# A change to a kernel

A Trainium2 kernel in raw Bass. Each change is traced through the code before it is run; then its result is given, and at the end why.

## The inputs

From the reference program:

~~~python
kernel_name = 'mk_dlrm_tower_d1_rec_r8_1a981c'
~~~

The reference program's inputs, by name, type and shape:

~~~text
dense_ctx: float32 [2048, 16]
ids: int32 [2048, 40]
tbl_0: float32 [125000, 32]
tbl_1: float32 [1000, 32]
tbl_2: float32 [12500, 32]
tbl_3: float32 [12500, 32]
tbl_4: float32 [1000, 32]
tbl_5: float32 [12500, 32]
tbl_6: float32 [12500, 32]
tbl_7: float32 [12500, 32]
tbl_8: float32 [1000, 32]
tbl_9: float32 [1250, 32]
tbl_10: float32 [12500, 32]
tbl_11: float32 [1250, 32]
tbl_12: float32 [1250, 32]
tbl_13: float32 [12500, 32]
tbl_14: float32 [1250, 32]
tbl_15: float32 [125000, 32]
tbl_16: float32 [125000, 32]
tbl_17: float32 [1000, 32]
tbl_18: float32 [1000, 32]
tbl_19: float32 [1000, 32]
tbl_20: float32 [12500, 32]
tbl_21: float32 [1250, 32]
tbl_22: float32 [125000, 32]
tbl_23: float32 [12500, 32]
tbl_24: float32 [1250, 32]
tbl_25: float32 [125000, 32]
tbl_26: float32 [125000, 32]
tbl_27: float32 [1000, 32]
tbl_28: float32 [12500, 32]
tbl_29: float32 [1000, 32]
tbl_30: float32 [1000, 32]
tbl_31: float32 [1000, 32]
tbl_32: float32 [1250, 32]
tbl_33: float32 [1250, 32]
tbl_34: float32 [1000, 32]
tbl_35: float32 [1250, 32]
tbl_36: float32 [1250, 32]
tbl_37: float32 [12500, 32]
tbl_38: float32 [1000, 32]
tbl_39: float32 [1250, 32]
W_top1: float32 [796, 512]
b_top1: float32 [512]
W_top2: float32 [512, 256]
b_top2: float32 [256]
W_top3: float32 [256, 1]
L0_rec_W: float32 [780, 32, 32]
~~~

## The kernel

This version passes the check below.

~~~python
from contextlib import ExitStack
import numpy as np
import concourse.bass as bass
from concourse import mybir
P = 128
B = 2048
F = 40
D = 32
NS = 4
N = B // NS
NT = N // P
GS = P // D
NG = F // GS
OHG = 2
GG = NG - OHG
PV = 125
SLOT = 4
SPT = D // SLOT
STEPS = [(gs, gd) for gs in range(NG) for gd in range(gs + 1)]
ROW = [g * (g + 1) // 2 for g in range(NG + 1)]
OWN = [(3, 0, 0), (0, 1, 0), (0, 2, 0), (2, 3, 0), (1, 2, 1), (1, 3, 1)]
NJ = len(STEPS)
KT = (NJ + SPT - 1) // SPT
UNITS = [2 if gs != gd else 1 for gs, gd in STEPS]
UOFF = [sum(UNITS[:j]) for j in range(NJ + 1)]
NU = UOFF[-1]
LAST = NJ - 1
H1, H2 = 512, 256
RING = 3
PR = 4
WR = 5
WC = 4
NWC = (NJ + WC - 1) // WC
STAGES = 3
SR = 4
ZC = 3
OR = 5
DENSE = 16
SELW = D + (SPT - 1) * SLOT
ALU = mybir.AluOpType
ACT = mybir.ActivationFunctionType
F32, F32R, BF16, F16, I32 = (mybir.dt.float32, mybir.dt.float32r, mybir.dt.bfloat16, mybir.dt.float16,
                             mybir.dt.int32)
EARLY = 3
HOT_LEAD = 2
EARLY_TURN_AT = {2: 50}
def turn_at(s, j):
    table = FIRST_TURN_AT if is_first(s) else TURN_AT
    return next((g for g in table if table[g] == j), None)
def lookups_at(s, j, kts):
    spread = FIRST_LOOKUP_AT if is_first(s) else LOOKUP_AT
    return [(g, k) for g, (a, b) in enumerate(spread) for k in range(kts[g]) if a + k * (b - a) // kts[g] == j]
def is_first(s):
    return isinstance(s, int) and s == 0
def take_at(s, j):
    return next((g for g, (a, b) in enumerate(FIRST_LOOKUP_AT if is_first(s) else LOOKUP_AT) if b - 1 == j), None)
def nth(s, g):
    steps = [(step, 0, group) for group, step in FIRST_TURN_AT.items()]
    steps += [(step, 1, group) for group, step in EARLY_TURN_AT.items()]
    steps += [(b - 1, 1, group) for group, (a, b) in enumerate(FIRST_LOOKUP_AT)]
    order = [(slice_, group) for _, slice_, group in sorted(steps)]
    return EARLY + order.index((s, g)) if isinstance(s, int) and (s, g) in order else s * NG + g
FIRST_TURN_AT = {3: 0, 4: 5, 5: 10, 6: 16, 7: 23, 8: 30, 9: 38}
TURN_AT = {3: 0, 4: 2, 5: 8, 6: 16, 7: 22, 8: 28, 9: 32}
FIRST_LOOKUP_AT = [(24, 30), (31, 36)]
LOOKUP_AT = [(33, 41), (44, 49)]
MOVE_AT = {0: 47, 1: 50}
SPLIT_AT = {c: 8 + 2 * (c - KT) for c in range(KT, NWC)}
MLP_AT = [(3, 8), (9, 16), (17, 22), (23, 28), (29, 32), (41, 43), (43, 44)]
MLP_K = [KT] * (H1 // P) + [H1 // P] * (H2 // P) + [H2 // P]
NM = len(MLP_K)
ZCOPY_AT = 29
def mlp_at(j):
    return [(t, k) for t, (a, b) in enumerate(MLP_AT) for k in range(MLP_K[t])
            if a + k * (b - a) // MLP_K[t] == j]
def ring_slot(u):
    return 1 if u == NU - 1 else u % RING
def unit_before(u):
    return next(v for v in range(u - 1, -NU, -1) if ring_slot(v % NU) == ring_slot(u))
def stack_slot(g):
    return (g - 1) % (SR - 1) if g else SR - 1
def row_before(g):
    return next((back, r) for back, rows in ((0, range(g - 1, -1, -1)), (1, range(NG - 1, -1, -1)))
                for r in rows if stack_slot(r) == stack_slot(g))
def z_tile_done(j):
    return j // SPT if j % SPT == SPT - 1 or j == NJ - 1 else None
def build(nc, vocab, ids_oh, ids_g, ctxT, w_pairs, w1, w2, vecs, consts, tables, scratch,
          w_parts, out):
    kts = [vocab[g * GS] // PV for g in range(OHG)]
    KTM = max(kts)
    OHSTEPS = sum(kts)
    assert all(v == kts[i // GS] * PV for i, v in enumerate(vocab[:OHG * GS]))
    with ExitStack() as ctx:
        def sb(name, shape, dt):
            return ctx.enter_context(nc.sbuf_tensor(name, shape, dt))
        def sem(name):
            return ctx.enter_context(nc.semaphore(name))
        ring = ctx.enter_context(nc.psum_tensor("ring", [P, RING, 2, N], F32))
        zbank = ctx.enter_context(nc.psum_tensor("zbank", [P, N], F32))
        misc = ctx.enter_context(nc.psum_tensor("misc", [P, N], F32))
        wst = sb("wst", [P, WR, GS, P], F32R)
        stack = sb("stack", [P, SR, GS, N], F32R)
        ehi = sb("ehi", [P, N], F32R)
        elo = sb("elo", [P, N], F32R)
        w1s = sb("w1s", [P, KT, H1], F32)
        w2s = sb("w2s", [P, H1 // P, H2], F32)
        vec = sb("vec", [P, 8], F32)
        con = sb("con", [P, consts.shape[1]], F32)
        enat = sb("enat", [P, GG, NT, P], F32)
        eT = sb("eT", [P, NG, N], F32)
        enext = sb("enext", [P, OHG, N], F32)
        idx = sb("idx", [P, GG, NT, GS], I32)
        idraw = sb("idraw", [P, OHG * GS * B // P], I32)
        idhalf = sb("idhalf", [P, OHG * GS * B // P], F16)
        idb = sb("idb", [P, OHG, GS, N], F16)
        hot = sb("hot", [P, OR, GS, N], BF16)
        tsplit = [sb(f"tsplit{g}", [P, 3, GS, kts[g], D], BF16) for g in range(OHG)]
        prod = sb("prod", [P, PR, 2, N], F32)
        zcur = sb("zcur", [P, ZC, N], F32)
        zprev = sb("zprev", [P, KT, N], F32)
        def taken_to(g):
            return enext[:, g] if g < OHG else eT[:, g]
        h1 = sb("h1", [P, H1 // P, N], F32)
        h2 = sb("h2", [P, H2 // P, N], F32)
        yrow = sb("yrow", [1, N], F32)
        dense = sb("dense", [DENSE, N], F32)
        def stage(g):
            return h1[:].rearrange("p k n -> p (k n)")[0:PV, (g % 2) * GS * KTM * D:(g % 2 + 1) * GS * KTM * D]\
                .rearrange("p (f k d) -> p f k d", f=GS, d=D)
        def rest(g):
            return h2[:].rearrange("p k n -> p (k n)")[0:PV, 0:GS * KTM * D].rearrange("p (f k d) -> p f k d", f=GS, d=D)
        def w_raw(c):
            return w1s[0:w_rows(c), c % KT]
        def w_part(c, part):
            return prod[0:w_rows(c), c, part] if c < PR else zprev[0:w_rows(c), part * STAGES + (c - PR) % STAGES]
        def w_rows(c):
            return min(WC, NJ - c * WC) * D
        sel = con[:, 0:SELW]
        dsel = con[0:DENSE, SELW:SELW + GS * D]
        c0 = SELW + GS * D
        vcol = [con[:, c0 + g * KTM:c0 + (g + 1) * KTM] for g in range(OHG)]
        ident = con[:, c0 + OHG * KTM:c0 + OHG * KTM + P]
        b1c, b2c, w3c = vec[:, 0:4], vec[:, 4:6], vec[:, 6:8]
        idraw_in = sem("idraw_in")
        idhalf_ready = sem("idhalf_ready")
        idhalf_out = sem("idhalf_out")
        con_in = sem("con_in")
        vec_in = sem("vec_in")
        wraw_in = [sem(f"wraw_in{c}") for c in range(NWC)]
        w_hi = sem("w_hi")
        w_lo = sem("w_lo")
        w_out = [sem(f"w_out{c}") for c in range(NWC)]
        w_in = [sem(f"w_in{i}") for i in range(WR)]
        elo_ready = sem("elo_ready")
        elo_stacked = sem("elo_stacked")
        stack_in = [sem(f"stack_in{i}") for i in range(SR)]
        w1_in = sem("w1_in")
        w2_in = sem("w2_in")
        table_in = [sem(f"table_in{g}") for g in range(OHG)]
        part_hi = sem("part_hi")
        part_rest = sem("part_rest")
        part_mid = sem("part_mid")
        part_lo = sem("part_lo")
        idb_in = [sem(f"idb_in{g}") for g in range(OHG)]
        idx_in = [sem(f"idx_in{g}") for g in range(GG)]
        gathered = [sem(f"gathered{g}") for g in range(GG)]
        dense_in = sem("dense_in")
        hot_ready = sem("hot_ready")
        hot_used = sem("hot_used")
        turned = sem("turned")
        mlp_ready = sem("mlp_ready")
        et_ready = sem("et_ready")
        et_moved = sem("et_moved")
        ehi_stacked = sem("ehi_stacked")
        mlp_ev = sem("mlp_ev")
        u_ready = sem("u_ready")
        multiplied = sem("multiplied")
        reduced = sem("reduced")
        z_ev = sem("z_ev")
        z_moved = sem("z_moved")
        y_stored = sem("y_stored")
        pool_passed = sem("pool_passed")
        pe_passed = sem("pe_passed")
        def last_dst(t):
            return ring[:, t % RING, 0] if t else misc[:]
        block = ctx.enter_context(nc.Block())
        def stacks(s, g):
            per_slice = sum(stack_slot(r) == stack_slot(g) for r in range(NG))
            return 32 * (s * per_slice + sum(stack_slot(r) == stack_slot(g) for r in range(g + 1)))
        def wait_apart(eng, s, value, passed):
            eng.wait_ge(s, value)
            eng.sem_inc(passed, 1)
        @block.sync
        def _(sp):
            def load_raw(c):
                sp.dma_start(w_raw(c), w_pairs[c * WC * D:c * WC * D + w_rows(c)]).then_inc(wraw_in[c], 16)
            def load_ids_broadcast(s):
                for g in range(OHG):
                    src = scratch.rearrange("(g f s n) -> s g f n", g=OHG, f=GS, s=NS)[s, g]
                    sp.dma_start(idb[:, g], src.partition_broadcast(P)).then_inc(idb_in[g], 16)
            def load_indices(s, g):
                sp.wait_ge(gathered[g - OHG], s * (16 * NT * GS))
                sp.dma_start(idx[:, g - OHG], ids_g[s, :, g - OHG]).then_inc(idx_in[g - OHG], 16)
            def build_stack(s, g):
                slot = stack_slot(g)
                sp.wait_ge(ehi_stacked, nth(s, g) + 1)
                sp.dma_start(stack[D:2 * D, slot].bitcast(F32), stack[0:D, slot].bitcast(F32)).then_inc(stack_in[slot], 16)
                sp.wait_ge(elo_stacked, nth(s, g) + 1)
                sp.dma_start(stack[3 * D:4 * D, slot].bitcast(F32), stack[2 * D:3 * D, slot].bitcast(F32)).then_inc(stack_in[slot], 16)
            def slice_loads(s, last=False):
                if not last:
                    sp.wait_ge(hot_ready, s * OHSTEPS + OHSTEPS)
                    load_ids_broadcast(s + 1)
                    load_indices(s + 1, OHG)
                if not is_first(s):
                    sp.wait_ge(reduced, s * NU)
                    sp.dma_start(dense[:], ctxT[s]).then_inc(dense_in, 16)
                for j in range(NJ):
                    if is_first(s):
                        for c in SPLIT_AT:
                            if SPLIT_AT[c] == j:
                                store_parts(c)
                    g = turn_at(s, j)
                    if g is not None:
                        build_stack(s, g)
                        if not last:
                            load_indices(s + 1, g)
                    for g in EARLY_TURN_AT:
                        if EARLY_TURN_AT[g] == j and not last:
                            build_stack(s + 1, g)
                    g = take_at(s, j)
                    if g is not None and not last:
                        build_stack(s + 1, g)
                    if is_first(s) and j == max(SPLIT_AT.values()):
                        sp.wait_ge(w_lo, NWC)
                        sp.dma_start(w1s[:], w1).then_inc(w1_in, 16)
                        sp.dma_start(w2s[:], w2).then_inc(w2_in, 16)
            def store_parts(c):
                sp.wait_ge(w_lo, c + 1)
                for part in range(2):
                    n = w_rows(c) // D
                    sp.dma_start(w_parts[c * WC:c * WC + n, part], w_part(c, part)).then_inc(w_out[c], 16)
                if c + KT < NWC:
                    load_raw(c + KT)
            sp.dma_start(idraw[:], ids_oh).then_inc(idraw_in, 16)
            load_raw(0)
            load_raw(1)
            sp.wait_ge(idhalf_ready, 1)
            sp.dma_start(scratch.rearrange("(p n) -> p n", p=P), idhalf[:]).then_inc(idhalf_out, 16)
            sp.dma_start(idx[:, 0], ids_g[0, :, 0]).then_inc(idx_in[0], 16)
            sp.dma_start(con[:], consts).then_inc(con_in, 16)
            load_raw(2)
            load_raw(3)
            sp.wait_ge(idhalf_out, 16)
            load_ids_broadcast(0)
            for c in range(4, KT):
                load_raw(c)
            for c in range(PR):
                store_parts(c)
            build_stack(0, 0)
            for c in range(PR, KT):
                store_parts(c)
            build_stack(0, 1)
            sp.dma_start(dense[:], ctxT[0]).then_inc(dense_in, 16)
            build_stack(0, 2)
            sp.dma_start(vec[:], vecs).then_inc(vec_in, 16)
            slice_loads(0)
            with sp.Fori(1, NS - 1) as s:
                slice_loads(s)
            slice_loads(NS - 1, last=True)
        @block.gpsimd
        def _(pool):
            def gather_slice(s):
                for g in range(GG):
                    pool.wait_ge(idx_in[g], s * 16 + 16)
                    if not is_first(s):
                        wait_apart(pool, turned, (s - 1) * GG + g + 1, pool_passed)
                    for f in range(GS):
                        for t in range(NT):
                            pool.indirect_dma_start(
                                out=enat[:, g, t, f * D:(f + 1) * D], out_offset=None,
                                in_=tables[(OHG + g) * GS + f],
                                in_offset=bass.IndirectOffsetOnAxis(ap=idx[:, g, t, f:f + 1], axis=0),
                            ).then_inc(gathered[g], 16)
            gather_slice(0)
            with pool.Fori(1, NS) as s:
                gather_slice(s)
        @block.vector
        def _(dve):
            def rest_of_tables(g):
                dve.wait_ge(part_hi, g + 1)
                if g:
                    dve.wait_ge(part_lo, g)
                nc.vector.tensor_tensor(rest(g), stage(g), tsplit[g][0:PV, 0], ALU.subtract).then_inc(part_rest, 1)
            def low_tables(g):
                dve.wait_ge(part_mid, g + 1)
                nc.vector.tensor_tensor(tsplit[g][0:PV, 2], rest(g), tsplit[g][0:PV, 1],
                                        ALU.subtract).then_inc(part_lo, 1)
            def build_hot(s, g, k):
                n = sum(kts[:g]) + k
                if k == 0:
                    dve.wait_ge(idb_in[g], s * 16 + 16)
                if n >= OR:
                    dve.wait_ge(hot_used, s * OHSTEPS + (n - OR + 1))
                elif n == 0 and not is_first(s):
                    dve.wait_ge(hot_used, s * OHSTEPS)
                nc.vector.tensor_scalar(hot[0:PV, n % OR], idb[0:PV, g], vcol[g][0:PV, k:k + 1],
                                        None, ALU.is_equal).then_inc(hot_ready, 1)
            def split_w(c):
                dve.wait_ge(w_hi, c + 1)
                if c >= PR + STAGES:
                    dve.wait_ge(w_out[c - STAGES], 16 * 2)
                nc.vector.tensor_tensor(w_part(c, 1).bitcast(F32R), w_raw(c), w_part(c, 0),
                                        ALU.subtract).then_inc(w_lo, 1)
            def low_parts(s, g):
                dve.wait_ge(et_ready, nth(s, g) + 1)
                if g or not is_first(s):
                    dve.wait_ge(elo_stacked, nth(s, g))
                nc.vector.tensor_tensor(elo[:], taken_to(g), ehi[:].bitcast(F32),
                                        ALU.subtract).then_inc(elo_ready, 1)
            def multiply(s, last=False):
                for j, (gs, gd) in enumerate(STEPS):
                    if not last:
                        for g, k in lookups_at(s, j + HOT_LEAD, kts):
                            build_hot(s + 1, g, k)
                    for u in range(UOFF[j], UOFF[j + 1]):
                        dve.wait_ge(u_ready, s * NU + u + 1)
                        if j in (0, 2):
                            dve.wait_ge(et_moved, s * OHG + gd + 1)
                        if u >= PR or not is_first(s):
                            dve.wait_ge(reduced, s * NU + (u - PR + 1))
                        elif u < PR:
                            dve.wait_ge(w_out[u], 16 * 2)
                        e_d = eT[:, gd:gd + 1, :].to_broadcast([P, 2, N])
                        nc.vector.tensor_tensor(prod[:, u % PR], ring[:, ring_slot(u)], e_d,
                                                ALU.mult).then_inc(multiplied, 1)
                        if u == UOFF[j + 1] - 1:
                            g = turn_at(s, j - 1)
                            if g is not None:
                                low_parts(s, g)
                            if not last:
                                for g in EARLY_TURN_AT:
                                    if EARLY_TURN_AT[g] == j - 1:
                                        low_parts(s + 1, g)
                                g = take_at(s, j - 1)
                                if g is not None:
                                    low_parts(s + 1, g)
                    if is_first(s):
                        for c in SPLIT_AT:
                            if SPLIT_AT[c] == j:
                                split_w(c)
            dve.wait_ge(idraw_in, 16)
            nc.vector.tensor_copy(idhalf[:], idraw[:]).then_inc(idhalf_ready, 1)
            split_w(0)
            rest_of_tables(0)
            split_w(1)
            low_tables(0)
            dve.wait_ge(con_in, 16)
            for k in range(kts[0]):
                if k == OR:
                    rest_of_tables(1)
                elif k == OR + 2:
                    low_tables(1)
                build_hot(0, 0, k)
            split_w(2)
            split_w(3)
            for k in range(kts[1]):
                build_hot(0, 1, k)
                if k == OR - 1:
                    low_parts(0, 0)
            for c in range(PR, KT):
                split_w(c)
            low_parts(0, 1)
            low_parts(0, 2)
            multiply(0)
            with dve.Fori(1, NS - 1) as s:
                multiply(s)
            multiply(NS - 1, last=True)
        @block.scalar
        def _(act):
            def take_group(s, g):
                if g >= OHG and not is_first(s):
                    act.wait_ge(multiplied, (s - 1) * NU + UOFF[ROW[NG - 1] + g + 1])
                nc.scalar.activation(ehi[:], misc[:], ACT.Copy)
                nc.scalar.activation(taken_to(g), misc[:], ACT.Copy).then_inc(et_ready, 1)
                back, row = row_before(g)
                if not (back and is_first(s)):
                    act.wait_ge(u_ready, (s - back) * NU + UOFF[ROW[row + 1]])
                act.wait_ge(et_ready, nth(s, g) + 1)
                for f in range(GS):
                    cp = nc.scalar.activation(stack[0:D, stack_slot(g), f], taken_to(g)[f * D:(f + 1) * D], ACT.Copy)
                cp.then_inc(ehi_stacked, 1)
                act.wait_ge(elo_ready, nth(s, g) + 1)
                for f in range(GS):
                    cp = nc.scalar.activation(stack[2 * D:3 * D, stack_slot(g), f], elo[f * D:(f + 1) * D].bitcast(F32), ACT.Copy)
                cp.then_inc(elo_stacked, 1)
            def move_group(s, g):
                if not is_first(s):
                    act.wait_ge(multiplied, (s - 1) * NU + UOFF[ROW[NG - 1] + g + 1])
                nc.scalar.activation(eT[:, g], enext[:, g], ACT.Copy).then_inc(et_moved, 1)
            def load_w(s, j):
                if is_first(s):
                    act.wait_ge(w_out[j // WC], 16 * 2)
                act.dma_start(wst[:, j % WR].bitcast(F32), w_parts[j].partition_broadcast(2)).then_inc(w_in[j % WR], 16)
            def split_w(c):
                act.wait_ge(wraw_in[c], 16)
                if c >= PR + STAGES:
                    act.wait_ge(w_out[c - STAGES], 16 * 2)
                nc.scalar.activation(w_part(c, 0).bitcast(F32R), w_raw(c), ACT.Copy).then_inc(w_hi, 1)
            def take_z(s, k):
                dst = zcur[:, k] if k < ZC else zprev[:, k]
                nc.scalar.activation(dst, zbank[:], ACT.Copy).then_inc(z_ev, 1)
            def take_mlp(t, done, src):
                act.wait_ge(mlp_ready, done + t + 1)
                if t < H1 // P:
                    nc.scalar.activation(h1[:, t], src, ACT.Relu, bias=b1c[:, t:t + 1]).then_inc(mlp_ev, 1)
                elif t < NM - 1:
                    m = t - H1 // P
                    nc.scalar.activation(h2[:, m], src, ACT.Relu, bias=b2c[:, m:m + 1]).then_inc(mlp_ev, 1)
                else:
                    nc.scalar.activation(yrow[:], src[0:1], ACT.Copy).then_inc(mlp_ev, 1)
            def store_y(s):
                act.wait_ge(mlp_ev, s * NM + NM)
                act.dma_start(out[s], yrow[:]).then_inc(y_stored, 16)
            def slice_copies(s, last=False):
                if not is_first(s):
                    act.wait_ge(reduced, s * NU)
                    take_z(s - 1, KT - 1)
                for j in range(NJ):
                    if is_first(s):
                        for c in SPLIT_AT:
                            if SPLIT_AT[c] == j:
                                split_w(c)
                    if j + WR < NJ or not last:
                        act.wait_ge(u_ready, s * NU + UOFF[j + 1])
                        load_w(s + (j + WR) // NJ, (j + WR) % NJ)
                    k = z_tile_done(j - 1) if j else None
                    if k is not None:
                        act.wait_ge(reduced, s * NU + UOFF[j])
                        take_z(s, k)
                    g = turn_at(s, j)
                    if g is not None:
                        act.wait_ge(turned, s * GG + (g - OHG + 1))
                        take_group(s, g)
                    for g in EARLY_TURN_AT:
                        if EARLY_TURN_AT[g] == j and not last:
                            act.wait_ge(turned, (s + 1) * GG + (g - OHG + 1))
                            take_group(s + 1, g)
                    if not is_first(s):
                        for t, k in mlp_at(j):
                            if k == MLP_K[t] - 1:
                                take_mlp(t, (s - 1) * NM, misc[:])
                                if t == NM - 1:
                                    store_y(s - 1)
                    if j == ZCOPY_AT:
                        if is_first(s):
                            for c in range(NWC - STAGES, NWC):
                                act.wait_ge(w_out[c], 16 * 2)
                        act.wait_ge(z_ev, s * KT + ZC)
                        nc.scalar.activation(zprev[:, 0:ZC], zcur[:], ACT.Copy).then_inc(z_moved, 1)
                    g = take_at(s, j)
                    if g is not None and not last:
                        act.wait_ge(hot_used, (s + 1) * OHSTEPS + sum(kts[:g + 1]))
                        take_group(s + 1, g)
                    for g in MOVE_AT:
                        if MOVE_AT[g] == j and not last:
                            move_group(s + 1, g)
            def load_tables(g):
                for f in range(GS):
                    act.dma_start(stage(g)[:, f], tables[g * GS + f].rearrange("(p k) d -> p k d", k=kts[g]))\
                       .then_inc(table_in[g], 16)
            def split_tables(g):
                act.wait_ge(table_in[g], 16 * GS)
                nc.scalar.activation(tsplit[g][0:PV, 0], stage(g), ACT.Copy).then_inc(part_hi, 1)
                act.wait_ge(part_rest, g + 1)
                nc.scalar.activation(tsplit[g][0:PV, 1], rest(g), ACT.Copy).then_inc(part_mid, 1)
            load_tables(0)
            split_w(0)
            split_w(1)
            load_tables(1)
            split_tables(0)
            split_tables(1)
            for g in range(1, GG):
                act.dma_start(idx[:, g], ids_g[0, :, g]).then_inc(idx_in[g], 16)
            for c in range(2, KT):
                split_w(c)
            for j in range(WR):
                load_w(0, j)
            for g in range(OHG):
                act.wait_ge(hot_used, sum(kts[:g + 1]))
                take_group(0, g)
                move_group(0, g)
            act.wait_ge(turned, 1)
            take_group(0, 2)
            slice_copies(0)
            act.wait_ge(vec_in, 16)
            with act.Fori(1, NS - 1) as s:
                slice_copies(s)
            slice_copies(NS - 1, last=True)
            act.wait_ge(reduced, NS * NU)
            take_z(NS - 1, KT - 1)
            for t in range(NM):
                take_mlp(t, (NS - 1) * NM, last_dst(t))
            store_y(NS - 1)
            act.wait_ge(y_stored, NS * 16)
        @block.tensor
        def _(pe):
            def look_up(s, g, k):
                n = sum(kts[:g]) + k
                if k == 0 and is_first(s):
                    pe.wait_ge(part_lo, g + 1)
                pe.wait_ge(hot_ready, s * OHSTEPS + n + 1)
                for part in range(3):
                    for f in range(GS):
                        mm = nc.tensor.matmul(misc[f * D:(f + 1) * D], tsplit[g][0:PV, part, f, k],
                                              hot[0:PV, n % OR, f], start=(k == 0 and part == 0),
                                              stop=(k == kts[g] - 1 and part == 2))
                mm.then_inc(hot_used, 1)
            def turn(s, g):
                pe.wait_ge(gathered[g - OHG], s * (16 * NT * GS) + 16 * NT * GS)
                for t in range(NT):
                    mm = nc.tensor.transpose(misc[:, t * P:(t + 1) * P], enat[:, g - OHG, t], ident)
                mm.then_inc(turned, 1)
            def make_unit(s, u):
                j = next(i for i in range(NJ) if UOFF[i + 1] > u)
                gs, gd = STEPS[j]
                h = u - UOFF[j]
                if h == 0:
                    if gd == 0:
                        pe.wait_ge(stack_in[stack_slot(gs)], stacks(s, gs))
                    pe.wait_ge(w_in[j % WR], (s * (NJ // WR) + j // WR + 1) * 16)
                v = unit_before(u)
                if v >= 0 or not is_first(s):
                    pe.wait_ge(multiplied, s * NU + v + 1)
                if gs != gd:
                    parts = [(2 * h + i, i) for i in range(2)]
                else:
                    parts = [(a, i) for i in range(2) for a in sorted({a for a, d, half in OWN if half == i})]
                for n, (a, i) in enumerate(parts):
                    mm = nc.tensor.matmul(ring[:, ring_slot(u), i], wst[:, j % WR, a], stack[:, stack_slot(gs), a],
                                          start=(n == 0 or parts[n - 1][1] != i),
                                          stop=(n == len(parts) - 1 or parts[n + 1][1] != i))
                mm.then_inc(u_ready, 1)
            def reduce(s, j):
                gs, gd = STEPS[j]
                k, m = j // SPT, j % SPT
                pick = sel[:, SELW - D - m * SLOT:SELW - m * SLOT]
                if m == 0 and (k or not is_first(s)):
                    pe.wait_ge(z_ev, s * KT + k)
                in_tile = range(k * SPT, j)
                last = z_tile_done(j) is not None
                if last and k == KT - 1:
                    if is_first(s):
                        pe.wait_ge(dense_in, 16)
                    else:
                        wait_apart(pe, dense_in, s * 16 + 16, pe_passed)
                    for a in range(GS):
                        nc.tensor.matmul(zbank[a * D:(a + 1) * D], dsel[:, a * D:(a + 1) * D], dense[:],
                                         start=False, stop=(gs == gd and a >= 2), skip_group_check=True)
                u = UOFF[j]
                if gs != gd:
                    for h in range(2):
                        pe.wait_ge(multiplied, s * NU + u + h + 1)
                        for i in range(2):
                            a = 2 * h + i
                            fresh = m == 0 or (a >= 2 and all(STEPS[q][0] == STEPS[q][1] for q in in_tile))
                            mm = nc.tensor.matmul(zbank[a * D:(a + 1) * D], pick, prod[:, (u + h) % PR, i],
                                                  start=fresh, stop=last, skip_group_check=True)
                        mm.then_inc(reduced, 1)
                else:
                    pe.wait_ge(multiplied, s * NU + u + 1)
                    for i in range(2):
                        mm = nc.tensor.matmul(zbank[i * D:(i + 1) * D], pick, prod[:, u % PR, i],
                                              start=(m == 0), stop=last, skip_group_check=True)
                    mm.then_inc(reduced, 1)
            def mlp(s, t, k, dst):
                if t < H1 // P:
                    if t == 0 and k == 0:
                        pe.wait_ge(z_moved, s + 1)
                    if t == 0 and k >= ZC:
                        pe.wait_ge(z_ev, s * KT + k + 1)
                    w, x = w1s[:, k, t * P:(t + 1) * P], zprev[:, k]
                elif t < NM - 1:
                    if k == 0:
                        pe.wait_ge(mlp_ev, s * NM + H1 // P)
                    m = t - H1 // P
                    w, x = w2s[:, k, m * P:(m + 1) * P], h1[:, k]
                else:
                    if k == 0:
                        pe.wait_ge(mlp_ev, s * NM + NM - 1)
                    w, x, dst = w3c[:, k:k + 1], h2[:, k], dst[0:1]
                mm = nc.tensor.matmul(dst, w, x, start=(k == 0), stop=(k == MLP_K[t] - 1))
                if k == MLP_K[t] - 1:
                    mm.then_inc(mlp_ready, 1)
            def slice_steps(s, last=False):
                misc_free = (et_ready, s * NG + EARLY)
                for j in range(NJ):
                    if j < LAST:
                        make_unit(s, UOFF[j + 1])
                    elif not last:
                        make_unit(s + 1, 0)
                    if j:
                        reduce(s, j - 1)
                    elif not is_first(s):
                        reduce(s - 1, LAST)
                    if j < LAST and UNITS[j + 1] == 2:
                        make_unit(s, UOFF[j + 1] + 1)
                    g = turn_at(s, j)
                    if g is not None:
                        pe.wait_ge(*misc_free)
                        turn(s, g)
                        misc_free = (et_ready, nth(s, g) + 1)
                    for g in EARLY_TURN_AT:
                        if EARLY_TURN_AT[g] == j and not last:
                            pe.wait_ge(*misc_free)
                            turn(s + 1, g)
                            misc_free = (et_ready, nth(s + 1, g) + 1)
                    if not is_first(s):
                        for t, k in mlp_at(j):
                            if k == 0:
                                pe.wait_ge(*misc_free)
                                misc_free = (mlp_ev, (s - 1) * NM + t + 1)
                            mlp(s - 1, t, k, misc[:])
                    if not last:
                        for g, k in lookups_at(s, j, kts):
                            if k == 0:
                                pe.wait_ge(*misc_free)
                                misc_free = (et_ready, nth(s + 1, g) + 1)
                            look_up(s + 1, g, k)
                    elif LAST - KT < j < LAST:
                        if j == LAST - KT + 1:
                            pe.wait_ge(*misc_free)
                        mlp(s, 0, j - (LAST - KT + 1), last_dst(0))
            pe.wait_ge(con_in, 16)
            for g in range(EARLY):
                if g:
                    pe.wait_ge(et_ready, g)
                if g < OHG:
                    for k in range(kts[g]):
                        look_up(0, g, k)
                else:
                    make_unit(0, 0)
                    turn(0, g)
            slice_steps(0)
            pe.wait_ge(w1_in, 16)
            pe.wait_ge(w2_in, 16)
            pe.wait_ge(vec_in, 16)
            with pe.Fori(1, NS - 1) as s:
                slice_steps(s)
            slice_steps(NS - 1, last=True)
            reduce(NS - 1, LAST)
            for t in range(NM):
                if t == 1:
                    pe.wait_ge(multiplied, NS * NU)
                if t > RING:
                    pe.wait_ge(mlp_ev, (NS - 1) * NM + t - RING + 1)
                for k in range(0 if t else KT - 1, MLP_K[t]):
                    mlp(NS - 1, t, k, last_dst(t))
def field_order(vocab):
    small = sorted((f for f in range(F) if vocab[f] % PV == 0), key=lambda f: (vocab[f], f))[:OHG * GS]
    return small + [f for f in range(F) if f not in small]
def pair_index(i, j):
    return i * (2 * F - i - 1) // 2 + (j - i - 1)
def lay_out_pairs(W, order):
    def mat(src, dst):
        return W[pair_index(src, dst)] if src < dst else W[pair_index(dst, src)].T
    pairs = np.zeros((NJ, D, GS, GS, D), W.dtype)
    for j, (gs, gd) in enumerate(STEPS):
        for a in range(GS):
            for b in range(GS):
                if gs != gd or any((a, b) == own[:2] for own in OWN):
                    pairs[j, :, a, b] = mat(order[gs * GS + a], order[gd * GS + b])
    return pairs.reshape(NJ * D, GS * P)
def top_rows(order):
    rows = np.zeros((P, KT), np.int64)
    for j, (gs, gd) in enumerate(STEPS):
        k, m = j // SPT, j % SPT
        for a in range(GS):
            for q in range(GS):
                if gs != gd:
                    pair = (order[gs * GS + a], order[gd * GS + q])
                elif any((q, a) == own[1:] for own in OWN):
                    source = next(own[0] for own in OWN if (q, a) == own[1:])
                    pair = (order[gs * GS + source], order[gs * GS + q])
                else:
                    continue
                rows[a * D + m * SLOT + q, k] = pair_index(min(pair), max(pair))
    for a in range(GS):
        for r in range(SLOT):
            rows[a * D + (SPT - 1) * SLOT + r, KT - 1] = F * (F - 1) // 2 + a * SLOT + r
    return rows
def constants(kts):
    KTM = max(kts)
    sel = np.zeros((P, SELW), np.float32)
    sel[np.arange(P), SELW - D + np.arange(P) // D] = 1
    dsel = np.zeros((P, GS * D), np.float32)
    for r in range(DENSE):
        dsel[r, (r // SLOT) * D + (SPT - 1) * SLOT + r % SLOT] = 1
    vcol = np.zeros((P, len(kts), KTM), np.float32)
    for g, k in enumerate(kts):
        vcol[:, g, :k] = np.arange(P)[:, None] * k + np.arange(k)
    return np.concatenate([sel, dsel, vcol.reshape(P, -1), np.eye(P, dtype=np.float32)], axis=1)
def kernel(dense_ctx, ids, W_top1, b_top1, W_top2, b_top2, W_top3, L0_rec_W, **tables):
    import numpy as _np
    import concourse.bacc as _bacc
    from concourse import mybir as _mybir
    from concourse.bass_utils import run_bass_kernel_spmd as _run
    tabs = [_np.asarray(tables[f"tbl_{f}"]) for f in range(F)]
    order = field_order([t.shape[0] for t in tabs])
    vocab = [tabs[f].shape[0] for f in order]
    kts = [vocab[g * GS] // PV for g in range(OHG)]
    idT = _np.asarray(ids).T[order]
    noh = OHG * GS
    w_pairs = lay_out_pairs(_np.asarray(L0_rec_W), order)
    arrays = {
        "ids_oh": idT[:noh].reshape(P, -1),
        "ids_g": idT[noh:].reshape(GG, GS, NS, NT, P).transpose(2, 4, 0, 3, 1),
        "ctxT": _np.asarray(dense_ctx).reshape(NS, N, DENSE).transpose(0, 2, 1),
        "w_pairs": w_pairs,
        "w1": _np.asarray(W_top1)[top_rows(order)],
        "w2": _np.asarray(W_top2).reshape(H1 // P, P, H2).transpose(1, 0, 2),
        "vecs": _np.concatenate([_np.asarray(x).reshape(-1, P).T for x in (b_top1, b_top2, W_top3)], axis=1),
        "consts": constants(kts),
    }
    for i, f in enumerate(order):
        arrays[f"table{i}"] = tabs[f]
    arrays = {k: _np.ascontiguousarray(v) for k, v in arrays.items()}
    nc = _bacc.Bacc("TRN2", target_bir_lowering=False, num_devices=1)
    ap = {k: nc.dram_tensor(k, v.shape, _mybir.dt.from_np(v.dtype), kind="ExternalInput").ap()
          for k, v in arrays.items()}
    scratch = nc.dram_tensor("scratch", (noh * B,), F16, kind="Internal").ap()
    w_parts = nc.dram_tensor("w_parts", (NJ, 2, D, GS * P), F32, kind="Internal").ap()
    out = nc.dram_tensor("y", (NS, 1, N), F32, kind="ExternalOutput").ap()
    build(nc, vocab, ap["ids_oh"], ap["ids_g"], ap["ctxT"], ap["w_pairs"], ap["w1"], ap["w2"], ap["vecs"],
          ap["consts"], [ap[f"table{i}"] for i in range(F)], scratch, w_parts, out)
    r = _run(nc, [arrays], core_ids=[0])
    return r.results[0]["y"].reshape(B, 1)
~~~

## The check

Each version is built for the chip and then run in the instruction-level simulator with its race detector on. The run must end, and the outputs must be finite and agree with the reference within bounds. A version can fail by a data race, a semaphore race, a deadlock, NaN or inf, wrong values, a read of memory that it has not written, or a refusal by the build. The simulator fills memory that was never written with NaN and refuses most reads of bytes that still belong to an earlier tile. The race detector takes semaphore waits and drains, with what follows from them, as order. Queue order serves between TensorE's matmuls and transposes, except in the row-tile case below; on another engine it does not order a compute instruction's write after an earlier compute instruction's read, whatever the distance. It also counts as data races, when nothing orders them, two engines on one PSUM bank and 32-partition quadrant, reads included; two matmuls from different row tiles of one tiling mode into one bank and quadrant; and two Pool instructions in which different Q7 cores both read or both write the same 16 partitions, the cores being counted from each operand's start partition. A wait on an engine's compute instruction covers its earlier compute instructions. Most reads of SBUF or PSUM bytes last written under another tensor's name are refused, padding included.

## Change 1, to the kernel above

~~~diff
--- before.py
+++ after.py
@@ -42,34 +42,38 @@
 F32, F32R, BF16, F16, I32 = (mybir.dt.float32, mybir.dt.float32r, mybir.dt.bfloat16, mybir.dt.float16,
                              mybir.dt.int32)
 EARLY = 3
+TURN_AT = {3: 0, 4: 2, 5: 8, 6: 16, 7: 22, 8: 28, 9: 32}
+EARLY_TURN_AT = {2: 50}
+LOOKUP_AT = [(33, 41), (44, 49)]
+MOVE_AT = {0: 47, 1: 50}
 HOT_LEAD = 2
-EARLY_TURN_AT = {2: 50}
+FIRST_TURN_AT = {3: 0, 4: 5, 5: 11, 6: 17, 7: 24, 8: 30, 9: 38}
+FIRST_LOOKUP_AT = [(30, 37), (39, 46)]
+SPLIT_AT = {c: 8 + 2 * (c - KT) for c in range(KT, NWC)}
+MLP_AT = [(3, 8), (9, 16), (17, 22), (23, 28), (29, 32), (41, 43), (43, 44)]
+MLP_K = [KT] * (H1 // P) + [H1 // P] * (H2 // P) + [H2 // P]
+NM = len(MLP_K)
+W1_AT = 42
+ZCOPY_AT = 29
+def is_first(s):
+    return isinstance(s, int) and s == 0
 def turn_at(s, j):
     table = FIRST_TURN_AT if is_first(s) else TURN_AT
     return next((g for g in table if table[g] == j), None)
+def early_turn_at(j):
+    return next((g for g in EARLY_TURN_AT if EARLY_TURN_AT[g] == j), None)
 def lookups_at(s, j, kts):
     spread = FIRST_LOOKUP_AT if is_first(s) else LOOKUP_AT
     return [(g, k) for g, (a, b) in enumerate(spread) for k in range(kts[g]) if a + k * (b - a) // kts[g] == j]
-def is_first(s):
-    return isinstance(s, int) and s == 0
 def take_at(s, j):
-    return next((g for g, (a, b) in enumerate(FIRST_LOOKUP_AT if is_first(s) else LOOKUP_AT) if b - 1 == j), None)
+    spread = FIRST_LOOKUP_AT if is_first(s) else LOOKUP_AT
+    return next((g for g, (a, b) in enumerate(spread) if b - 1 == j), None)
 def nth(s, g):
     steps = [(step, 0, group) for group, step in FIRST_TURN_AT.items()]
     steps += [(step, 1, group) for group, step in EARLY_TURN_AT.items()]
     steps += [(b - 1, 1, group) for group, (a, b) in enumerate(FIRST_LOOKUP_AT)]
     order = [(slice_, group) for _, slice_, group in sorted(steps)]
     return EARLY + order.index((s, g)) if isinstance(s, int) and (s, g) in order else s * NG + g
-FIRST_TURN_AT = {3: 0, 4: 5, 5: 10, 6: 16, 7: 23, 8: 30, 9: 38}
-TURN_AT = {3: 0, 4: 2, 5: 8, 6: 16, 7: 22, 8: 28, 9: 32}
-FIRST_LOOKUP_AT = [(24, 30), (31, 36)]
-LOOKUP_AT = [(33, 41), (44, 49)]
-MOVE_AT = {0: 47, 1: 50}
-SPLIT_AT = {c: 8 + 2 * (c - KT) for c in range(KT, NWC)}
-MLP_AT = [(3, 8), (9, 16), (17, 22), (23, 28), (29, 32), (41, 43), (43, 44)]
-MLP_K = [KT] * (H1 // P) + [H1 // P] * (H2 // P) + [H2 // P]
-NM = len(MLP_K)
-ZCOPY_AT = 29
 def mlp_at(j):
     return [(t, k) for t, (a, b) in enumerate(MLP_AT) for k in range(MLP_K[t])
             if a + k * (b - a) // MLP_K[t] == j]
@@ -118,12 +122,12 @@
         prod = sb("prod", [P, PR, 2, N], F32)
         zcur = sb("zcur", [P, ZC, N], F32)
         zprev = sb("zprev", [P, KT, N], F32)
-        def taken_to(g):
-            return enext[:, g] if g < OHG else eT[:, g]
         h1 = sb("h1", [P, H1 // P, N], F32)
         h2 = sb("h2", [P, H2 // P, N], F32)
         yrow = sb("yrow", [1, N], F32)
         dense = sb("dense", [DENSE, N], F32)
+        def taken_to(g):
+            return enext[:, g] if g < OHG else eT[:, g]
         def stage(g):
             return h1[:].rearrange("p k n -> p (k n)")[0:PV, (g % 2) * GS * KTM * D:(g % 2 + 1) * GS * KTM * D]\
                 .rearrange("p (f k d) -> p f k d", f=GS, d=D)
@@ -225,13 +229,13 @@
                         build_stack(s, g)
                         if not last:
                             load_indices(s + 1, g)
-                    for g in EARLY_TURN_AT:
-                        if EARLY_TURN_AT[g] == j and not last:
-                            build_stack(s + 1, g)
+                    g = early_turn_at(j)
+                    if g is not None and not last:
+                        build_stack(s + 1, g)
                     g = take_at(s, j)
                     if g is not None and not last:
                         build_stack(s + 1, g)
-                    if is_first(s) and j == max(SPLIT_AT.values()):
+                    if is_first(s) and j == W1_AT:
                         sp.wait_ge(w_lo, NWC)
                         sp.dma_start(w1s[:], w1).then_inc(w1_in, 16)
                         sp.dma_start(w2s[:], w2).then_inc(w2_in, 16)
@@ -334,17 +338,13 @@
                         e_d = eT[:, gd:gd + 1, :].to_broadcast([P, 2, N])
                         nc.vector.tensor_tensor(prod[:, u % PR], ring[:, ring_slot(u)], e_d,
                                                 ALU.mult).then_inc(multiplied, 1)
-                        if u == UOFF[j + 1] - 1:
-                            g = turn_at(s, j - 1)
+                    g = turn_at(s, j - 1)
+                    if g is not None:
+                        low_parts(s, g)
+                    if not last:
+                        for g in (early_turn_at(j - 1), take_at(s, j - 1)):
                             if g is not None:
-                                low_parts(s, g)
-                            if not last:
-                                for g in EARLY_TURN_AT:
-                                    if EARLY_TURN_AT[g] == j - 1:
-                                        low_parts(s + 1, g)
-                                g = take_at(s, j - 1)
-                                if g is not None:
-                                    low_parts(s + 1, g)
+                                low_parts(s + 1, g)
                     if is_first(s):
                         for c in SPLIT_AT:
                             if SPLIT_AT[c] == j:
@@ -378,11 +378,11 @@
             multiply(NS - 1, last=True)
         @block.scalar
         def _(act):
-            def take_group(s, g):
+            def take_group(s, g, src=misc):
                 if g >= OHG and not is_first(s):
                     act.wait_ge(multiplied, (s - 1) * NU + UOFF[ROW[NG - 1] + g + 1])
-                nc.scalar.activation(ehi[:], misc[:], ACT.Copy)
-                nc.scalar.activation(taken_to(g), misc[:], ACT.Copy).then_inc(et_ready, 1)
+                nc.scalar.activation(ehi[:], src[:], ACT.Copy)
+                nc.scalar.activation(taken_to(g), src[:], ACT.Copy).then_inc(et_ready, 1)
                 back, row = row_before(g)
                 if not (back and is_first(s)):
                     act.wait_ge(u_ready, (s - back) * NU + UOFF[ROW[row + 1]])
@@ -442,10 +442,10 @@
                     if g is not None:
                         act.wait_ge(turned, s * GG + (g - OHG + 1))
                         take_group(s, g)
-                    for g in EARLY_TURN_AT:
-                        if EARLY_TURN_AT[g] == j and not last:
-                            act.wait_ge(turned, (s + 1) * GG + (g - OHG + 1))
-                            take_group(s + 1, g)
+                    g = early_turn_at(j)
+                    if g is not None and not last:
+                        act.wait_ge(turned, (s + 1) * GG + (g - OHG + 1))
+                        take_group(s + 1, g)
                     if not is_first(s):
                         for t, k in mlp_at(j):
                             if k == MLP_K[t] - 1:
@@ -465,6 +465,8 @@
                     for g in MOVE_AT:
                         if MOVE_AT[g] == j and not last:
                             move_group(s + 1, g)
+                if not is_first(s):
+                    act.wait_ge(y_stored, s * 16)
             def load_tables(g):
                 for f in range(GS):
                     act.dma_start(stage(g)[:, f], tables[g * GS + f].rearrange("(p k) d -> p k d", k=kts[g]))\
@@ -488,7 +490,7 @@
                 load_w(0, j)
             for g in range(OHG):
                 act.wait_ge(hot_used, sum(kts[:g + 1]))
-                take_group(0, g)
+                take_group(0, g, zbank if g else misc)
                 move_group(0, g)
             act.wait_ge(turned, 1)
             take_group(0, 2)
@@ -505,14 +507,14 @@
             act.wait_ge(y_stored, NS * 16)
         @block.tensor
         def _(pe):
-            def look_up(s, g, k):
+            def look_up(s, g, k, dst=misc):
                 n = sum(kts[:g]) + k
                 if k == 0 and is_first(s):
                     pe.wait_ge(part_lo, g + 1)
                 pe.wait_ge(hot_ready, s * OHSTEPS + n + 1)
                 for part in range(3):
                     for f in range(GS):
-                        mm = nc.tensor.matmul(misc[f * D:(f + 1) * D], tsplit[g][0:PV, part, f, k],
+                        mm = nc.tensor.matmul(dst[f * D:(f + 1) * D], tsplit[g][0:PV, part, f, k],
                                               hot[0:PV, n % OR, f], start=(k == 0 and part == 0),
                                               stop=(k == kts[g] - 1 and part == 2))
                 mm.then_inc(hot_used, 1)
@@ -610,11 +612,11 @@
                         pe.wait_ge(*misc_free)
                         turn(s, g)
                         misc_free = (et_ready, nth(s, g) + 1)
-                    for g in EARLY_TURN_AT:
-                        if EARLY_TURN_AT[g] == j and not last:
-                            pe.wait_ge(*misc_free)
-                            turn(s + 1, g)
-                            misc_free = (et_ready, nth(s + 1, g) + 1)
+                    g = early_turn_at(j)
+                    if g is not None and not last:
+                        pe.wait_ge(*misc_free)
+                        turn(s + 1, g)
+                        misc_free = (et_ready, nth(s + 1, g) + 1)
                     if not is_first(s):
                         for t, k in mlp_at(j):
                             if k == 0:
@@ -632,15 +634,12 @@
                             pe.wait_ge(*misc_free)
                         mlp(s, 0, j - (LAST - KT + 1), last_dst(0))
             pe.wait_ge(con_in, 16)
-            for g in range(EARLY):
-                if g:
-                    pe.wait_ge(et_ready, g)
-                if g < OHG:
-                    for k in range(kts[g]):
-                        look_up(0, g, k)
-                else:
-                    make_unit(0, 0)
-                    turn(0, g)
+            for g in range(OHG):
+                for k in range(kts[g]):
+                    look_up(0, g, k, zbank if g else misc)
+            make_unit(0, 0)
+            pe.wait_ge(et_ready, OHG)
+            turn(0, OHG)
             slice_steps(0)
             pe.wait_ge(w1_in, 16)
             pe.wait_ge(w2_in, 16)
~~~

### Trace

1. The diff in order.
- Schedule constants: `FIRST_TURN_AT` moves groups 5, 6 and 7 to 11, 17 and 24. `FIRST_LOOKUP_AT` becomes [(30,37),(39,46)]. `W1_AT = 42` is new, and `early_turn_at` replaces loops over a one-entry dict.
- `taken_to` is defined later in `build`.
- SP: early turn through the helper; `w1s`/`w2s` load at j=42 instead of j=20.
- DVE: `low_parts` calls leave the unit loop.
- ACT: `take_group` gains `src`, the early turn uses the helper, and `act.wait_ge(y_stored, s * 16)` ends each non-first slice. The prologue takes group 1 from `zbank`.
- PE: `look_up` gains `dst`; the prologue looks up group 1 into `zbank`, drops the wait on et_ready 1, and places `make_unit(0, 0)` ahead of `wait_ge(et_ready, OHG)`.

2. Names. KT=7 (55 steps over 8), WC=4, NWC=14, so SPLIT_AT is {7:8, ..., 13:20}. KT, NWC, H1, H2 and P are set above the moved lines. `src=misc` and `dst=misc` are evaluated after `misc` exists in `build`. `taken_to` is called only in later blocks. The names resolve.

3. Order of takes in slice 0. `nth` sorts (0,3),(5,4),(11,5),(17,6),(24,7),(30,8),(36,(1,0)),(38,9),(45,(1,1)),(50,(1,2)). The indices are 3,4,5,6,7,8 for groups 3..8, 9 for (1,0), 10 for group 9, 11 for (1,1), 12 for (1,2). ACT takes at j = 0,5,11,17,24,30,36,38,45,50, the same order. DVE calls `low_parts` one step later at 1,6,12,18,25,31,37,39,46,51, and SP builds stacks at the ACT steps. All three agree with `nth`; 13 takes end the slice, matching `misc_free = (et_ready, s * NG + EARLY)` = 13 for s=1.

4. `misc` in slice 0. `low_tables(1)` at k==OR+2=7 and the sizes of `stage` make kts[0] 8; kts[1] is at most 8, taken as 8 here. Lookups of group 0 fall at j=30,30,31,...,36. At j=30 does the lookup overwrite turn 8? `turn(s, g)` precedes it and sets misc_free to et_ready 9; the lookup at k==0 waits for that, which ACT raises after its second read. Turn 9 at 38 waits et_ready 10, raised by ACT's take at 36 after hot_used 24, whose last lookup is PE step 36. Lookup group 1 at 39 waits et_ready 11; the early turn at 50 waits 12. Every reuse has a wait.

5. Hot ring, OR=5. DVE builds at j for PE j+2: n=0,1 at 28, n=7 at 34, n=8,9 at 37, n=15 at 43. n=7 needs hot_used 16+3, reached at PE step 31; n=9 needs 16+5, PE step 33. PE at those steps waits for no multiply from DVE 34 or 37, so no cycle arises. n=0 of slice 1 waits hot_used 16.

6. Are stacks ready in time with the later turns? Row 5 starts at step 15, made at PE 14, turn 11. Row 6: step 21, PE 20, turn 17. Row 7: step 28, PE 27, turn 24. Row 8: step 36, PE 35, turn 30. Row 9: step 45, PE 44, turn 38. Take g at ACT j needs elo from DVE j+1, whose units PE makes at j before the turn. Slot reuse: group 7 follows row 4 (`u_ready` at UOFF[15]), (1,0) follows row 0, (1,1) follows row 7 (step 35, ACT at 45). All lie in the past, with no hang.

7. Splits beside the moved turns. ACT waits elo_ready in take 5 at j=11; DVE's j=12 runs multiply, `low_parts(0,5)`, then `split_w(9)`, which waits w_hi from ACT at 12. The order matches. At 17/18 it is the same with c=12, whose `w_out[9]` was stored by SP at 12. `load_w` needs chunk 7 first at ACT j=23, stored at SP 8.

8. `low_parts` out of the loop: it ran after unit UOFF[j+1]-1, which is the last unit of j, so the position is the same. At j=0 the argument -1 matches no table entry.

9. `W1_AT`. w1s holds raw weights until w_lo 14, and `sp.wait_ge(w_lo, NWC)` still stands; DVE's subtraction waited w_hi, so ACT's reads are covered too. PE waits w1_in and w2_in before slice 1. SP at 42 has already issued `build_stack(0,9)`, and the build at 45 follows. Closed.

10. Prologue, deadlock question. PE runs lookups of group 0 into `misc`, then group 1 into `zbank`, with no direct wait on ACT. DVE calls `low_parts(0,0)` after n=12, which needs hot_used 8, then waits et_ready 1; ACT gives that after hot_used 8 plus its splits and `load_w`, which need w_out 0 and 1 from SP. Nothing there needs PE beyond lookups. `make_unit(0,0)` waits stack_in[3] at 32 and w_in[0]; SP's `build_stack(0,0)` needs ehi_stacked 1 and elo_stacked 1 from `take_group(0,0)`, which skips the u_ready wait since `back` is 1. ACT's `take_group(0,1)` needs hot_used 16, raised by PE before `make_unit`. No cycle.

11. Prologue, data question. `zbank` is read twice by ACT in take (0,1); the second read raises et_ready to 2, and a wait on it covers the first. PE waits et_ready 2 before `turn(0, OHG)`, so `turn` may write `misc` and the later `reduce(0,0)` may write `zbank`. ACT reading `misc` while PE fills `zbank` touches separate banks: ring takes six, each of the others one, eight in all.

12. Stale bits in `zbank`. The Trainium skill says a starting matmul clears the bits of the bank in the quadrants it writes. Step 0 starts quadrants 0 and 1 (m==0); step 1 is the first write to quadrants 2 and 3, and `fresh` is true because only diagonal step 0 precedes it. Lookup values do not leak. The lookup itself starts each quadrant at k==0, part==0.

13. enext[0] is written at ACT 36; move (0,0) read it earlier on ACT, which ACT's et_ready wait in `take_group(0,1)` covers, and the elo_ready wait in `take_group(0,0)` covers DVE's read. DVE's second read at 37 precedes elo_ready. Move (1,0) at 47 waits multiplied through step 45, in reach.

14. `y_stored`. In slice s, `store_y(s - 1)` is issued at j=43; the end waits s*16: 16 after s=1, 48 after s=3, with exactly s DMAs issued. The final store gives 64 = NS*16. Only one store is in flight per wait, so no mixed count can meet it.

15. Weighing: the riskiest new access is group 1's lookup into `zbank`, later overwritten by `reduce`. `pe.wait_ge(et_ready, OHG)` closes the reads and `fresh` closes the bits. The reordered first slice agrees on every engine. The forecast is a pass.

Verdict before the run: it passes the check (chance of passing: 93 in 100).

### Result

The version passed the check.

## Why change 1 passed

A near version deadlocked:

~~~text
DeadlockException: Deadlock detected!
simulate(): machine quiescent with 14 timeline(s) still parked — deadlock:
  Core 0: DVE waits for PE, PE waits for DVE.
  The program has branches, so an instruction said to be still to come may never run.
  Core 0: DVE is stuck at I-1435 (TensorScalarPtr, kernel.py:307): hot_used (Sem174) is 16 and must be >= 17. PE I-4376 (Matmult, kernel.py:515) would add 1, but comes 14 instructions after I-4361, where PE is stuck; 31 more instructions would add to it.
  Core 0: PE is stuck at I-4361 (Matmult, kernel.py:540): multiplied (Sem182) is 42 and must be >= 43. DVE I-1438 (TensorTensor, kernel.py:335) would add 1, but comes 2 instructions after I-1435, whe
~~~

From that version to this one (the hunks that bear on the fault; 11 others are left out):

~~~diff
--- before.py
+++ after.py
@@ -43,16 +43,30 @@
                              mybir.dt.int32)
 EARLY = 3
+TURN_AT = {3: 0, 4: 2, 5: 8, 6: 16, 7: 22, 8: 28, 9: 32}
+EARLY_TURN_AT = {2: 50}
+LOOKUP_AT = [(33, 41), (44, 49)]
+MOVE_AT = {0: 47, 1: 50}
 HOT_LEAD = 2
-EARLY_TURN_AT = {2: 50}
+FIRST_TURN_AT = {3: 0, 4: 5, 5: 11, 6: 17, 7: 24, 8: 30, 9: 38}
+FIRST_LOOKUP_AT = [(30, 37), (39, 46)]
+SPLIT_AT = {c: 8 + 2 * (c - KT) for c in range(KT, NWC)}
+MLP_AT = [(3, 8), (9, 16), (17, 22), (23, 28), (29, 32), (41, 43), (43, 44)]
+MLP_K = [KT] * (H1 // P) + [H1 // P] * (H2 // P) + [H2 // P]
+NM = len(MLP_K)
+W1_AT = 42
+ZCOPY_AT = 29
+def is_first(s):
+    return isinstance(s, int) and s == 0
 def turn_at(s, j):
     table = FIRST_TURN_AT if is_first(s) else TURN_AT
     return next((g for g in table if table[g] == j), None)
+def early_turn_at(j):
+    return next((g for g in EARLY_TURN_AT if EARLY_TURN_AT[g] == j), None)
 def lookups_at(s, j, kts):
     spread = FIRST_LOOKUP_AT if is_first(s) else LOOKUP_AT
     return [(g, k) for g, (a, b) in enumerate(spread) for k in range(kts[g]) if a + k * (b - a) // kts[g] == j]
-def is_first(s):
-    return isinstance(s, int) and s == 0
 def take_at(s, j):
-    return next((g for g, (a, b) in enumerate(FIRST_LOOKUP_AT if is_first(s) else LOOKUP_AT) if b - 1 == j), None)
+    spread = FIRST_LOOKUP_AT if is_first(s) else LOOKUP_AT
+    return next((g for g, (a, b) in enumerate(spread) if b - 1 == j), None)
 def nth(s, g):
     steps = [(step, 0, group) for group, step in FIRST_TURN_AT.items()]
@@ -61,14 +75,4 @@
     order = [(slice_, group) for _, slice_, group in sorted(steps)]
     return EARLY + order.index((s, g)) if isinstance(s, int) and (s, g) in order else s * NG + g
-FIRST_TURN_AT = {3: 0, 4: 5, 5: 10, 6: 16, 7: 23, 8: 29, 9: 38}
-TURN_AT = {3: 0, 4: 2, 5: 8, 6: 16, 7: 22, 8: 28, 9: 32}
-FIRST_LOOKUP_AT = [(24, 28), (31, 36)]
-LOOKUP_AT = [(33, 41), (44, 49)]
-MOVE_AT = {0: 47, 1: 50}
-SPLIT_AT = {c: 8 + 2 * (c - KT) for c in range(KT, NWC)}
-MLP_AT = [(3, 8), (9, 16), (17, 22), (23, 28), (29, 32), (41, 43), (43, 44)]
-MLP_K = [KT] * (H1 // P) + [H1 // P] * (H2 // P) + [H2 // P]
-NM = len(MLP_K)
-ZCOPY_AT = 29
 def mlp_at(j):
     return [(t, k) for t, (a, b) in enumerate(MLP_AT) for k in range(MLP_K[t])
~~~

The place to check for this change is the five-slot `hot` ring in slice 0. DVE builds a one-hot tile `HOT_LEAD` = 2 steps before PE looks it up, ahead of that step's multiplies. From n = 5 it first waits `hot_used, s * OHSTEPS + (n - OR + 1)`. A safe rule, from the code: the lookup five earlier lies in a PE step before the DVE step that builds. PE's second `make_unit` precedes its lookups and can need that same DVE step's multiply.

The near version had `FIRST_LOOKUP_AT = [(24, 28), (31, 36)]`. With 8 lookups, k = 5 falls at 26, so it is built at DVE 24 and needs hot_used 17, which lookup 0 raises at PE 24. At PE 24 the second unit is 45; its ring slot was last used by unit 42, so it waits multiplied 43. Unit 42 is the first of step 24, and DVE multiplies it only after the build at which it is held. The message shows both waits: hot_used 16 of 17, multiplied 42 of 43.

`FIRST_LOOKUP_AT = [(30, 37), (39, 46)]` puts n = 5 at 34: built at DVE 32, against lookup 0 at PE 30. Later ones keep room: n = 9 is built at 37 and needs lookup 4, at PE 33. The kernel before change 1 was protected by (24, 30): n = 5 is built at 25, lookup 0 is at PE 24.

On a chip. No chip run of this version is shown, and a pass in the simulator leaves that open.

The trace in hindsight. The forecast was right. Step 5 decided it, by comparing the DVE step of a hot build with the PE step that frees its slot. It sampled n=7 and n=9 but did not write out n=5, the first tile of slice 1 whose wait needs a slice 1 lookup and the one that hung the near version; by recount it is built at 32 and needs PE 30. Step 4 took kts[1] as 8; the near message, with hot_used at 16 and the next wait at 17, agrees with OHSTEPS = 16. The pass settles the doubts on `zbank` in the prologue and on the moved takes, in the simulator only.

To carry over. When a change compresses or shifts a lookup schedule that feeds a small ring, list for each build the consumer step that frees its slot. Check that this step comes before the producer step that waits, counting what the consumer must wait for ahead of the lookup in the same step.
